# A change to a kernel

A Trainium2 kernel in raw Bass. Each change is traced through the code before it is run; then its result is given, and at the end why.

## The inputs

From the reference program:

~~~python
kernel_name = 'mk_decoder_postln_d2_seqx_r4_266c80'
~~~

The reference program's inputs, by name, type and shape:

~~~text
x: float32 [16, 128, 256]
ctx_1024: float32 [16, 128, 256]
L0_attn_q: float32 [256]
L0_attn_k: float32 [256]
L0_attn_log_decay: float32 [16]
L0_attn_norm_weight: float32 [256]
L0_attn_o_w: float32 [256, 256]
L0_xattn_Wq: float32 [256, 256]
L0_xattn_bq: float32 [256]
L0_xattn_Wk: float32 [256, 256]
L0_xattn_bk: float32 [256]
L0_xattn_Wv: float32 [256, 256]
L0_xattn_bv: float32 [256]
L0_xattn_Wo: float32 [256, 256]
L0_xattn_bo: float32 [256]
L0_ffn_w_gate: float32 [704, 256]
L0_ffn_w_up: float32 [704, 256]
L0_ffn_w_down: float32 [256, 704]
L1_attn_gamma1: float32 [256]
L1_attn_beta1: float32 [256]
L1_attn_wq: float32 [256, 16, 16]
L1_attn_wk: float32 [256, 16, 16]
L1_attn_wv: float32 [256, 16, 16]
L1_attn_wo: float32 [16, 16, 256]
L1_attn_w1: float32 [256, 1024]
L1_attn_b1: float32 [1024]
L1_attn_w2: float32 [1024, 256]
L1_attn_b2: float32 [256]
L1_xattn_Wq: float32 [256, 256]
L1_xattn_bq: float32 [256]
L1_xattn_Wk: float32 [256, 256]
L1_xattn_bk: float32 [256]
L1_xattn_Wv: float32 [256, 256]
L1_xattn_bv: float32 [256]
L1_xattn_Wo: float32 [256, 256]
L1_xattn_bo: float32 [256]
L1_ffn_gate_w: float32 [256, 8]
L1_ffn_gate_b: float32 [8]
L1_ffn_w1: float32 [8, 256, 512]
L1_ffn_b1: float32 [8, 512]
L1_ffn_w2: float32 [8, 512, 256]
L1_ffn_b2: float32 [8, 256]
~~~

## The kernel

This version passes the check below. Parts that the changes do not touch are left out, as marked.

~~~python
from contextlib import ExitStack
import numpy as np
import concourse.bass as bass
from concourse import mybir
ALU = mybir.AluOpType
ACT = mybir.ActivationFunctionType
AX = mybir.AxisListType
F32 = mybir.dt.float32
U32 = mybir.dt.uint32
P = 128
B = 16
D = 256
H = 16
DH = D // H
NS = 4
# ... lines 16 to 18 left out
FH = F0 // 2
F1 = 1024
F1C = F1 // P
E = 8
EH = 512
EHC = EH // P
EW_N = 2 * EH + EHC * D + EHC
# ... lines 26 to 36 left out
VO = 24
BATCHES = [range(0, 12), range(12, 16)]
REGION = [len(b) * P for b in BATCHES]
TILES = [2 * len(b) + E - 1 for b in BATCHES]
NTMAX = max(TILES)
NEW = 2
ZROWS = 2048
LAG = 24.0
HOP = 0.15
# ... lines 46 to 55 left out
    at, out = 0, {}
# ... lines 57 to 61 left out
    def __init__(self, at, prior, full, out, also=0):
        self.at, self.prior, self.full, self.out, self.also = at, prior, full, out, also
class Banks:
    def __init__(self):
        self.full, self.out = [0] * 8, [0] * 8
# ... lines 67 to 81 left out
        self.banks, self.lo, self.hi, self.at = banks, lo, hi, lo
    def take(self, n=1, tiled=False):
        at = self.at if self.at + n <= self.hi else self.lo
        self.at = at + n
        return self.banks.use(at, n, tiled)
# ... lines 87 to 89 left out
    def wait_ge(self, sem, value):
        if value > self.passed.get(sem.name, 0):
            self.passed[sem.name] = value
            self.e.wait_ge(sem, value)
# ... lines 94 to 100 left out
APPLY = (0, [("D", 0.45)])
# ... lines 102 to 178 left out
def plan_weights(u, take):
# ... lines 180 to 186 left out
    for kc in range(F0C):
        u["wdn", kc] = take()
        if kc % 2:
            yield 0.5, [("A", 0.8)]
    yield "done", "weights"
def plan_router(U, take):
    for b, samples in enumerate(BATCHES):
        for n in samples:
            u = U[n]
            yield "need", ("sample", n)
            u["x6T"] = take()
            yield 0.22, [("A", 0.4)]
            u["lg"] = take()
            yield 0.45, [("D", 0.7), ("A", 0.3)]
            yield 0, [("D", 2.0)]
# ... lines 202 to 240 stand in the diff
    ready = [LAG * s for s in range(len(slots))] + [0.0] * (len(others) + 1)
    free, done, stuck, order = {"PE": 0.0}, {}, {}, []
    live = set(range(len(parts)))
    while live:
        if not any(s in live for s in range(len(slots))):
            tail()
        able = [p for p in live if p not in stuck]
        first = min((p for p in able if p != last), key=lambda p: ready[p], default=last)
        if last in able and (first == last or ready[first] > free["PE"] + SLACK):
            if first == last or ready[last] <= max(free["PE"], ready[first]):
                first = last
        piece = next(parts[first], None)
        if piece is None:
            order.append(first)
            live.discard(first)
        elif piece[0] == "need":
            if piece[1] in done:
                ready[first] = max(ready[first], done[piece[1]])
            else:
                stuck[first] = piece[1]
        elif piece[0] == "done":
            done[piece[1]] = ready[first]
            for p in [p for p in stuck if stuck[p] == piece[1]]:
                ready[p] = max(ready[p], ready[first])
                del stuck[p]
        else:
            order.append(first)
            at = ready[first]
            if piece[0]:
                at = free["PE"] = max(free["PE"], at) + piece[0]
            for who, busy in piece[1]:
# ... lines 272 to 278 stand in the diff
    R, nR = spans(ROWS)
    C, nC = spans(COLS)
    T, nT = spans(CONST)
    banks = Banks()
# ... lines 283 to 286 left out
    U, M, WU = [{} for n in range(B)], [{} for b in BATCHES], {}
    start_fill = back.take()
    order = order_of([plan_slot(U, front.take, s) for s in range(NS)],
                     [plan_weights(WU, side_take), plan_router(U, side_take)], plan_moe(U, M, side_take),
                     lambda: side.__setitem__(0, whole))
    with ExitStack() as ctx:
# ... lines 293 to 296 left out
        def sems(name, n=NS):
            return [sem(f"{name}{i}") for i in range(n)]
# ... lines 299 to 308 left out
        ident = k_("ident")
# ... lines 310 to 314 left out
        XA, XB, Z, Y, AT = (sb(name, NS, D) for name in ("XA", "XB", "Z", "Y", "AT"))
        XT = sb("XT", NS, 2, P)
        cT = sb("cT", NS, 2, P)
        VS = sb("VS", NS, VP)
        PT = [sb(f"PT{s}", 2048) for s in range(NS)]
# ... lines 320 to 322 left out
        X6 = sb("X6", B, D)
        x6T = sb("x6T", 2, P)
        b2m = sb("b2m", D)
        gT = sb("gT", P)
        EW = [sb(f"EW{i}", EW_N) for i in range(NEW)]
        XS = [sb(f"XS{i}", D) for i in range(2)]
        XST = [sb(f"XST{i}", 2, P) for i in range(2)]
        HM = [sb(f"HM{i}", EHC, P) for i in range(2)]
        YB = [sb(f"YB{i}", D) for i in range(2)]
        G = [sb(f"G{i}", D) for i in range(2)]
        mv2 = sb("mv2", B, 9)
# ... lines 334 to 336 left out
        mx8 = sb("mx8", B, 8)
# ... lines 338 to 341 left out
        gates = sb("gates", B, E)
# ... lines 343 to 345 left out
        back_idx = sb("back_idx", B, 2, dtype=U32)
# ... lines 347 to 351 left out
        ps = ctx.enter_context(nc.psum_tensor("ps", [P, 8, 512], F32))
        xs_d = [nc.dram_tensor(f"xs_d{b}", (E * REGION[b] + TILES[b] * P, D), F32, kind="Internal").ap()
                for b in range(len(BATCHES))]
        ys_d = [nc.dram_tensor(f"ys_d{b}", (TILES[b] * P, D), F32, kind="Internal").ap()
                for b in range(len(BATCHES))]
        filled, emptied = sems("filled", 8), sems("emptied", 8)
        ld_col, ld_cst, ld_row, ld_dn, ld_b2 = (sem("ld_" + n) for n in ("col", "cst", "row", "dn", "b2"))
        ld_w, ld_gu, ld_xT, ld_x, ld_c = sems("ld_w", 3), sems("ld_gu", 2), sems("ld_xT"), sems("ld_x"), sems("ld_c")
        ld_e, ld_xs = sems("ld_e", NEW), sems("ld_xs", 2)
        stored, zeroed = sem("stored"), sem("zeroed")
        memsets, lam_exp, par_qk, oT_ready, lam_ready = (sem(n) for n in (
            "memsets", "lam_exp", "par_qk", "oT_ready", "lam_ready"))
        (scanned, squared, ss_ready, rs_ready, var_ready, root_ready, normed, turned, roped, with_bo, xn_ready,
         abs_ready, xq_ready, silu_ready, hy_ready, hq_ready, ones_ready, k1_ready, twice_ready,
         gelu_ready) = (sems(n) for n in (
# ... lines 367 to 369 left out
        wxn_ready, wabs_ready, wy_ready, wq_even, wq_odd = (sem(n) for n in (
            "wxn_ready", "wabs_ready", "wy_ready", "wq_even", "wq_odd"))
        lg_ready, pr_ready, mask_ready, idx_ready, tab_ready, back_ready, var6, root6, out_ready = (sem(n) for n in (
            "lg_ready", "pr_ready", "mask_ready", "idx_ready", "tab_ready", "back_ready", "var6", "root6", "out_ready"))
        scattered, ys_stored = sems("scattered", len(BATCHES)), sems("ys_stored", 2)
        gathered, joined = sems("gathered", 2), sems("joined", 2)
        vector_step = sem("vector_step")
        def v3(ap, n):
            return ap.rearrange("p (a b) -> p a b", b=n)
        def bc(ap, *shape):
            return ap.to_broadcast([ap.shape[0], *shape])
        def slot(n):
            return n % NS
        def turn(n):
            return n // NS
        def norm_count(n, k):
            return turn(n) * NLN + k + 1
# ... lines 387 to 407 left out
        spare = X6[:, :, :].rearrange("p a b -> p (a b)")
        raw = [(EW[0][:, 0:F0C * D], F0C * D), (EW[1][:, 0:F0C * D], F0C * D), (spare[:, 0:2 * F0], 2 * F0)]
        wq_tmp = [spare[:, 1408 + 1024 * i:1408 + 1024 * (i + 1)] for i in range(2)]
        ws = spare[:, 3456:3456 + 192].rearrange("p (a b c) -> p a b c", a=2, b=3)
        wq_parts = [(i, lo, min(512, n - lo)) for i, (_, n) in enumerate(raw) for lo in range(0, n, 512)]
        gu_ready = WU["wgu", 1, 1, 1]
        dn_ready = WU["wdn", F0C - 1]
# ... lines 415 to 420 stand in the diff
        def mm(k, o, pairs):
            for i, (a, b) in enumerate(pairs):
                last = k.e.matmul(o, a, b, start=(i == 0), stop=(i == len(pairs) - 1))
            return last
        def pe_transpose(k, u, src, n=2):
            for c in range(n):
                last = k.e.transpose(ps[:, u.at, c * P:(c + 1) * P], src[:, c * P:(c + 1) * P], ident)
            last.then_inc(filled[u.at], 1)
        def pe_scores(k, pair, lhsT, rhs, rows_):
            for c in range(NC):
                for n in range(NR):
                    lane, at = slice(n * HR, n * HR + rows_), pair[n // 2].at + n % 2
                    last = k.e.matmul(ps[:, at, c * P:(c + 1) * P], lhsT[lane, c * P:(c + 1) * P],
                                      rhs[lane, c * P:(c + 1) * P], start=True, stop=True)
                    if c == NC - 1:
                        last.then_inc(filled[at], 1)
        def pe_attention(k, n, a, X, rope):
# ... lines 438 to 445 left out
            k.wait_ge(ld_c[s], 16 * (turn(n) + 1))
            k.wait_ge(ld_w[1 + a], 16)
            mm(k, ps[:, u.at, :], [(cT[:, s, c, :], wkv[:, c, :]) for c in range(2)]).then_inc(filled[u.at], 1)
# ... lines 449 to 452 left out
            mm(k, ps[:, u.at, 0:D], [(XT[:, s, c, :], wq[:, c, :]) for c in range(2)]).then_inc(filled[u.at], 1)
# ... lines 454 to 457 left out
            for name, made, src in (("kT", "kv", rowsK(s)), ("qT", "q", rowsQ(s))):
                u, x = u_[name, a], u_[made, a]
                claim(k, u)
                if rope:
                    k.wait_ge(roped[s], turn(n) * 2 + (name == "qT") + 1)
# ... lines 463 to 489 left out
            for i in range(H):
# ... lines 491 to 494 left out
                last = k.e.matmul(ps[:, u.at, i * VO:i * VO + P], PT[s][:, i * P:(i + 1) * P],
# ... lines 496 to 514 left out
        def pe_sample(k, n):
# ... lines 516 to 536 left out
            for j in range(2):
# ... lines 538 to 541 left out
                for m in range(2):
                    last = mm(k, ps[:, u.at + m, 0:FH],
# ... lines 544 to 550 left out
            for i in range(F0C):
                last = k.e.transpose(ps[0:kw[i], u.at + i // 4, (i % 4) * P:(i % 4 + 1) * P],
# ... lines 553 to 555 left out
            u, x, hT = u_["dn"], u_["hqT"], v3(PT[s][:, 0:F0C * P], P)
# ... lines 557 to 571 left out
            for m in range(2):
                last = mm(k, ps[:, u.at, m * P:(m + 1) * P], [(q1[:, c, m * P:(m + 1) * P], XT[:, s, c, :])
# ... lines 574 to 583 left out
            for c in range(2):
                last = k.e.matmul(o[:, c, :], AT[:, s, c * P:(c + 1) * P], V1(s)[:, c, :], start=True, stop=True)
# ... lines 586 to 592 left out
            for c in range(2):
                last = k.e.matmul(o[:, c, :], qpT(s)[:, c, :], S1(s)[:, c, :], start=True, stop=True)
# ... lines 595 to 609 left out
            w1, w2, hT = v3(w("w1"), F1), v3(w("w2"), D), v3(half(s, 0), P)
            for m in range(2):
# ... lines 612 to 614 left out
                for j in range(4):
                    lo = (4 * m + j) * P
                    last = mm(k, ps[:, u.at, j * P:(j + 1) * P], [(w1[:, c, lo:lo + P], XT[:, s, c, :])
                                                                 for c in range(2)])
                last.then_inc(filled[u.at], 1)
# ... lines 620 to 625 left out
            mm(k, ps[:, u.at, 0:D], [(hT[:, m, :], w2[:, m, :]) for m in range(F1C)]).then_inc(filled[u.at], 1)
# ... lines 627 to 629 left out
        def pe_weights(k):
            for part in wq_parts:
                yield
            for i in range(2):
                rows6 = v3(raw[i][0], D)
                for c in range(2):
                    for j in range(2):
# ... lines 637 to 640 left out
                        for m in range(3 * j, 3 * j + 3):
                            last = k.e.transpose(ps[:, u.at, (m - 3 * j) * P:(m - 3 * j) * P + kw[m]],
                                                 rows6[0:kw[m], m, c * P:(c + 1) * P], ident[0:kw[m], 0:kw[m]])
                        last.then_inc(filled[u.at], 1)
                    yield
            rows2 = v3(raw[2][0], F0)
            for m in range(F0C):
# ... lines 648 to 651 left out
                for i in range(2):
                    last = k.e.transpose(ps[0:kw[m], u.at, i * P:(i + 1) * P], rows2[:, i, m * P:m * P + kw[m]], ident)
                last.then_inc(filled[u.at], 1)
                if m % 2:
                    yield
        def pe_router(k):
            wg3 = v3(w("gate"), E)
            for n in range(B):
# ... lines 660 to 663 left out
                pe_transpose(k, u, X6[:, n, :])
                yield
                u, x = u_["lg"], u_["x6T"]
                claim(k, u)
                k.wait_ge(emptied[x.at], x.out)
                mm(k, ps[:, u.at, 0:E], [(x6T[:, c, :], wg3[:, c, :]) for c in range(2)]).then_inc(filled[u.at], 1)
# ... lines 670 to 672 left out
                claim(k, u)
                k.wait_ge(mask_ready, n + 1)
                k.e.matmul(ps[:, u.at, 0:E], k_("before"), mask[:, :], start=True, stop=True)
# ... lines 676 to 734 stand in the diff
            k.wait_ge(par_qk, 1)
            k.wait_ge(ld_cst, 16)
            k.e.matmul(ps[:, u.at, 0:2], k_("block"), par[:, 0:2], start=True, stop=True).then_inc(filled[u.at], 1)
        def dve_stats(k, v, src, var):
            e = k.e
            k.after(k.step(e.bn_stats(v[:, 0:6], src)))
            k.after(k.step(e.bn_aggr(v[:, 6:8], v[:, 0:6])))
            return e.tensor_scalar(v[:, 8:9], v[:, 7:8], var, None, ALU.add)
        def dve_norm_stats(k, s, src, eps=1e-5):
            dve_stats(k, stat[:, s, :], src, eps).then_inc(var_ready[s], 1)
        def dve_norm(k, n, ln, src, dst):
# ... lines 746 to 748 left out
            k.e.tensor_scalar(dst, src, v[:, 6:7], v[:, 7:8], ALU.subtract, ALU.mult).then_inc(normed[s], 1)
        def dve_fp4_head(k, src, n, tmp, small, xn_sem):
# ... lines 751 to 756 left out
            e.tensor_tensor(v3(tmp[:, 0:n], DH), v3(src, DH), bc(ri.unsqueeze(2), m, DH), ALU.mult).then_inc(xn_sem, 1)
# ... lines 758 to 765 left out
        def dve_attention(k, n, a, X, rope, xout):
# ... lines 767 to 774 left out
            e.tensor_tensor(VS[:, s, 0:H * (DH + 1)].rearrange("p (h d) -> p h d", h=H)[:, :, 0:DH],
                            v3(ps[:, u.at, D:2 * D], DH), v3(bkv[:, D:2 * D], DH), ALU.add).then_inc(emptied[u.at], 1)
# ... lines 777 to 780 left out
            e.tensor_tensor(dst, v3(ps[:, u.at, 0:D], DH), v3(bq, DH), ALU.add).then_inc(emptied[u.at], 1)
            yield
            if rope:
                cosb = bc(k_("cos").unsqueeze(1), H, DH)
                for i, (src, to, made) in enumerate(((AT, rowsK, "kv"), (Z, rowsQ, "q"))):
# ... lines 786 to 790 left out
                    k.wait_ge(turned[s], turn(n) * 2 + i + 1)
                    e.tensor_tensor(dst, dst, v3(Y[:, s, :], DH), ALU.add).then_inc(roped[s], 1)
# ... lines 793 to 916 left out
            e.tensor_tensor(Z[:, s, :], ps[:, u.at, 0:D], r("b2"), ALU.add).then_inc(emptied[u.at], 1)
# ... lines 918 to 941 left out
        def dve_router(k):
            e = k.e
            for n in range(B):
# ... lines 945 to 951 left out
                e.tensor_scalar(lg[:, :], lg[:, :], gm[:, 0:1], None, ALU.subtract).then_inc(lg_ready, 1)
# ... lines 953 to 962 left out
                e.tensor_tensor(mask[:, :], sel[:, n, 0, :], sel[:, n, 1, :], ALU.add).then_inc(mask_ready, 1)
# ... lines 964 to 970 left out
                e.tensor_tensor(base[:, b, :], ps[:, u.at, E:2 * E], run, ALU.add).then_inc(emptied[u.at], 1)
# ... lines 972 to 977 left out
        def dve_table(k, b):
            e, nt, lo, hi = k.e, TILES[b], BATCHES[b][0], BATCHES[b][-1] + 1
            c, end, shift, region = cnt[:, 0, :], cnt[:, 1, :], cnt[:, 2, :], k_(f"region{b}")
            hit, tiles = below[0:1, 0:nt, :], k_("tiles")[0:1, 0:nt]
            owner, gone, rows_ = (tcol[0:1, i, 0:nt] for i in range(3))
            u = U[hi - 1]["rank"]
            k.wait_ge(emptied[u.at], u.out)
            k.after(k.step(e.tensor_tensor(c, base[:, b, :], region, ALU.subtract)))
            k.after(k.step(e.tensor_scalar(c, c, 1.0 / P, 0.5 - 0.5 / P, ALU.mult, ALU.add)))
            k.after(k.step(e.tensor_scalar(c, c, ROUND, None, ALU.add)))
            k.after(k.step(e.tensor_scalar(c, c, ROUND, None, ALU.subtract)))
            k.after(k.step(e.tensor_tensor_scan(end, ones[:, 0:E], c, 0.0, ALU.mult, ALU.add)))
            k.after(k.step(e.tensor_tensor(hit, bc(end[0:1, :].unsqueeze(1), nt, E), bc(tiles.unsqueeze(2), nt, E),
                                           ALU.is_le)))
            k.after(k.step(e.tensor_reduce(owner, hit, AX.X, ALU.add)))
            k.after(k.step(e.tensor_tensor(hit, hit, bc(c[0:1, :].unsqueeze(1), nt, E), ALU.mult)))
            k.after(k.step(e.tensor_reduce(gone, hit, AX.X, ALU.add)))
            k.after(k.step(e.tensor_tensor(rows_, tiles, gone, ALU.subtract)))
            k.after(k.step(e.scalar_tensor_tensor(out=rows_, in0=owner, scalar=float(REGION[b] // P), in1=rows_,
                                                  op0=ALU.mult, op1=ALU.add)))
            if b:
                at = first_tile[b]
                for i in range(2):
                    k.wait_ge(ld_xs[i], 16 * ((at + 1 - i) // 2))
                for i in range(NEW):
                    k.wait_ge(ld_e[i], 16 * ((at + NEW - 1 - i) // NEW))
            k.after(k.step(e.tensor_scalar(tab[0:1, 0, 0:nt], rows_, float(P), None, ALU.mult)))
            e.tensor_scalar(tab[0:1, 1, 0:nt], owner, float(E - 1), float(P), ALU.min, ALU.mult).then_inc(tab_ready, 1)
            spot = below[:, :, :].rearrange("p a b -> p (a b)")[:, 0:(hi - lo) * 2 * E].rearrange(
                "p (n i e) -> p n i e", i=2, e=E)
            k.after(k.step(e.tensor_tensor(shift, end, c, ALU.subtract)))
            k.after(k.step(e.scalar_tensor_tensor(out=shift, in0=shift, scalar=float(P), in1=region, op0=ALU.mult,
                                                  op1=ALU.subtract)))
            for n in range(lo, hi):
                moved = k.step(e.tensor_tensor(spot[:, n - lo, :, :], sel[:, n, :, :], bc(shift.unsqueeze(1), 2, E),
                                               ALU.mult))
            k.after(moved)
            k.after(k.step(e.tensor_reduce(tcol[:, :, :].rearrange("p a b -> p (a b)")[:, 0:(hi - lo) * 2],
                                           spot.rearrange("p n i e -> p (n i) e"), AX.X, ALU.add)))
            k.after(k.step(e.tensor_tensor(posf[:, lo:hi, :], posf[:, lo:hi, :],
# ... lines 1018 to 1076 stand in the diff
            k.after(k.step(e.tensor_scalar(lam[:, :], lam[:, :], 1.0, None, ALU.add)))
            e.reciprocal(lam[:, :], lam[:, :]).then_inc(lam_ready, 1)
            k.wait_ge(ld_col, 16)
            e.tensor_tensor(par[:, 0:2], c_("q"), c_("k"), ALU.mult).then_inc(par_qk, 1)
# ... lines 1081 to 1083 left out
            k.after(k.step(e.tensor_tensor(par[:, 4:6], par[:, 2:4], c_("nw"), ALU.mult)))
            k.wait_ge(ld_w[0], 16)
            for c in range(2):
                e.tensor_scalar(oT[:, c, :], oT[:, c, :], par[:, 4 + c:5 + c], None, ALU.mult).then_inc(oT_ready, 1)
        def act_copy(k, u, dst):
            k.wait_ge(filled[u.at], u.full)
            k.e.copy(dst, v3(ps[:, u.at, 0:D], P)).then_inc(emptied[u.at], 1)
# ... lines 1091 to 1093 left out
        def act_attention(k, n, a, rope):
# ... lines 1095 to 1104 left out
            e.activation(KT(s), ps[:, u.at, :], ACT.Identity, scale=k_("kkeep"),
                         bias=k_("kminus")).then_inc(emptied[u.at], 1)
            u = u_["qT", a]
            k.wait_ge(filled[u.at], u.full)
            e.copy(QT(s), ps[:, u.at, :]).then_inc(emptied[u.at], 1)
# ... lines 1110 to 1113 left out
            e.copy(QT(s), ps[:, u.at, :]).then_inc(emptied[u.at], 1)
# ... lines 1115 to 1127 left out
        def act_turn_affine(k, n, j):
            s, u = slot(n), U[n]["nT", j]
            k.wait_ge(filled[u.at], u.full)
            for c in range(2):
                ins = k.e.activation(XT[:, s, c, :], ps[:, u.at, c * P:(c + 1) * P], ACT.Identity,
                                     scale=c_("gamma")[:, c:c + 1], bias=c_("beta")[:, c:c + 1])
            ins.then_inc(emptied[u.at], 1)
        def act_sample(k, n):
            e, s, u_ = k.e, slot(n), U[n]
            sq = v3(KB[s][:, 0:2 * P], P)
            for c in range(2):
                k.wait_ge(emptied[start_fill.at], start_fill.out)
                k.wait_ge(scanned[s], turn(n) * 2 + c + 1)
# ... lines 1141 to 1161 left out
            u, hT = u_["hqT"], v3(PT[s][:, 0:F0C * P], P)
# ... lines 1163 to 1165 left out
            e.copy(hT[0:kw[5], 5, :], ps[0:kw[5], u.at + 1, P:2 * P]).then_inc(emptied[u.at], 1)
# ... lines 1167 to 1173 left out
            k.wait_ge(k1_ready[s], turn(n) + 1)
            k.wait_ge(ones_ready[s], turn(n) + 1)
            e.copy(V1(s)[:, :, 0:P], v3(ps[:, u.at, D:2 * D], P)).then_inc(emptied[u.at], 1)
# ... lines 1177 to 1185 left out
            hT = v3(half(s, 0), P)
            for m in range(2):
                u = u_["w1", m]
                k.wait_ge(filled[u.at], u.full)
                for j in range(4):
                    i = 4 * m + j
                    ins = e.activation(hT[:, i, :], ps[:, u.at, j * P:(j + 1) * P], ACT.Gelu, bias=c_("b1")[:, i:i + 1])
                ins.then_inc(emptied[u.at], 1)
# ... lines 1194 to 1200 left out
        def act_weights(k):
# ... lines 1202 to 1204 left out
            for i in range(2):
                for c in range(2):
                    for j in range(2):
# ... lines 1208 to 1210 left out
                        k.e.copy(wgu[:, c, at:at + tot], ps[:, u.at, 0:tot]).then_inc(emptied[u.at], 1)
                    yield
            for i in range(F0C):
                u = WU["wdn", i]
                k.wait_ge(filled[u.at], u.full)
                k.e.copy(wdn[0:kw[i], i, :], ps[0:kw[i], u.at, 0:D]).then_inc(emptied[u.at], 1)
                if i % 2:
                    yield
        def act_router(k):
            for n in range(B):
                act_copy(k, U[n]["x6T"], x6T[:, :, :])
                yield
                k.wait_ge(lg_ready, n + 1)
                k.e.activation(pr[:, :], lg[:, :], ACT.Exp).then_inc(pr_ready, 1)
# ... lines 1225 to 1266 stand in the diff
            k.e.activation(lam[:, :], c_("ld"), ACT.Exp, scale=-1.0).then_inc(lam_exp, 1)
        def pool_root(k, v):
            return k.e.tensor_tensor(v[:, 7:8], v[:, 8:9], mhalf[:, :], ALU.pow)
        def pool_norm(k, n, ln):
            s = slot(n)
            k.wait_ge(var_ready[s], norm_count(n, ln))
            pool_root(k, stat[:, s, :]).then_inc(root_ready[s], 1)
        def pool_attention(k, n, a, X, rope):
            e, s, u_ = k.e, slot(n), U[n]
            yield
            x = u_["xT", a]
            k.wait_ge(emptied[x.at], x.out)
            e.tensor_tensor(X[:, s, :], X[:, s, :], r("bo" + "02"[a]), ALU.add).then_inc(with_bo[s], 1)
            yield
            if rope:
                sinb, hf = k_("sin"), DH // 2
                for i, (rows_, made) in enumerate(((AT, "kv"), (Z, "q"))):
# ... lines 1284 to 1286 left out
                    if i:
                        k.wait_ge(roped[s], turn(n) * 2 + 1)
                    for to, frm in ((0, hf), (hf, 0)):
                        ins = e.tensor_tensor(tmp[:, :, to:to + hf], src[:, :, frm:frm + hf],
                                              bc(sinb[:, to:to + hf].unsqueeze(1), H, hf), ALU.mult)
                    ins.then_inc(turned[s], 1)
# ... lines 1293 to 1302 left out
        def pool_sample(k, n):
# ... lines 1304 to 1306 left out
            k.wait_ge(ss_ready[s], turn(n) + 1)
# ... lines 1308 to 1317 left out
            for j in range(2):
                h = v3(KB[s][:, j * FH:(j + 1) * FH], DH)
                y, m = v3(half(s, j)[:, 512:512 + FH], DH), FH // DH
                k.wait_ge(hy_ready[s], turn(n) * 2 + j + 1)
                e.tensor_tensor(h, y, bc(sm[:, s, j, 1, 0:m].unsqueeze(2), m, DH), ALU.mult).then_inc(hq_ready[s], 1)
# ... lines 1323 to 1339 left out
            e.tensor_tensor(XB[:, s, :], XB[:, s, :], XA[:, s, :], ALU.add).then_inc(twice_ready[s], 1)
# ... lines 1341 to 1348 left out
        def pool_weights(k):
            for i, (f, lo, width) in enumerate(wq_parts):
                if i % 2:
# ... lines 1352 to 1354 left out
                    k.e.tensor_tensor(part, y, bc(ws[:, 1, 1, 0:m].unsqueeze(2), m, DH), ALU.mult).then_inc(wq_odd, 1)
                yield
            for piece in range(4 + F0C // 2):
                yield
        def pool_router(k):
            for n in range(B):
                b = batch_of[n]
                yield
                yield
                yield
                k.wait_ge(zeroed, 16 * len(zero_parts))
                k.wait_ge(idx_ready, n + 1)
                for i in range(2):
# ... lines 1368 to 1410 stand in the diff
            e.memset(ones[:, :], 1.0).then_inc(memsets, 1)
            e.memset(VS[:, :, :], 0.0).then_inc(memsets, 1)
            k.wait_ge(memsets, 3)
            e.memset(VS[:, :, 0:H * (DH + 1)].rearrange("p t (h d) -> p t h d", h=H)[:, :, :, DH],
# ... lines 1415 to 1417 left out
        def rows_of(ap, n):
            return ap[n * P:(n + 1) * P, :]
        zero_parts = [(b, lo, min(ZROWS, E * REGION[b] + TILES[b] * P - lo)) for b in range(len(BATCHES))
                      for lo in range(0, E * REGION[b] + TILES[b] * P, ZROWS)]
        def sp_xT(k, n):
            k.e.dma_start(Y[:, slot(n), :], rows_of(xTg, n)).then_inc(ld_xT[slot(n)], 16)
        def sp_rows(k, n):
            k.e.dma_start(XA[:, slot(n), :], rows_of(xg, n)).then_inc(ld_x[slot(n)], 16)
        def sp_ctx(k, n):
            k.e.dma_start(cT[:, slot(n), :, :].rearrange("p a b -> p (a b)"), rows_of(cTg, n)).then_inc(ld_c[slot(n)], 16)
# ... lines 1428 to 1445 left out
        def sp_sample(k, n):
# ... lines 1447 to 1451 left out
            if n == 0:
                u = WU["wdn", F0C - 1]
                k.wait_ge(filled[u.at], u.full)
                k.e.dma_start(b2m[0:E, :], moe_b2).then_inc(ld_b2, 16)
# ... lines 1456 to 1475 left out
        def sp_tile_rows(k, at):
            b, j = tile_of[at]
            k.wait_ge(tab_ready, b + 1)
            k.wait_ge(scattered[b], 32 * len(BATCHES[b]))
            if at >= 2:
                b0, j0 = tile_of[at - 2]
                u = M[b0]["xT", j0]
                k.wait_ge(filled[u.at], u.full)
            v = k.e.value_load(tab[0:1, 0, j:j + 1], min_val=0, max_val=E * REGION[b] + (TILES[b] - 1) * P)
            k.e.dma_start(XS[at % 2][:, :], xs_d[b][bass.ds(v, P), :]).then_inc(ld_xs[at % 2], 16)
        def sp_tile_weights(k, at):
            b, j = tile_of[at]
            k.wait_ge(tab_ready, b + 1)
            if at >= NEW:
                b0, j0 = tile_of[at - NEW]
                u = M[b0]["y", j0]
                k.wait_ge(filled[u.at], u.full)
            v = k.e.value_load(tab[0:1, 1, j:j + 1], min_val=0, max_val=(E - 1) * P)
            k.e.dma_start(EW[at % NEW][:, :], moe_w[bass.ds(v, P), :]).then_inc(ld_e[at % NEW], 16)
        def sp_tile_store(k, at):
            b, j = tile_of[at]
# ... lines 1497 to 1538 stand in the diff
            e.dma_start(col[:, :], cols).then_inc(ld_col, 16)
            sp_xT(k, 0)
            e.dma_start(cst[:, :], const).then_inc(ld_cst, 16)
            e.dma_start(wall[:, 0:w0], wts[:, 0:w0]).then_inc(ld_w[0], 16)
# ... lines 1543 to 1554 left out
            for b, lo, n in zero_parts:
                e.dma_start(xs_d[b][lo:lo + n, :], zeros[0:n, :]).then_inc(zeroed, 16)
# ... lines 1557 to 1586 left out
        def _(e):
# ... lines 1588 to 1590 left out
            k.wait_ge(stored, 16 * B)
# ... lines 1592 to 1654 left out
~~~

## The check

Each version is built for the chip and then run in the instruction-level simulator with its race detector on. The run must end, and the outputs must be finite and agree with the reference within bounds. A version can fail by a data race, a semaphore race, a deadlock, NaN or inf, wrong values, a read of memory that it has not written, or a refusal by the build. The simulator fills memory that was never written with NaN and refuses most reads of bytes that still belong to an earlier tile.

## Change 1, to the kernel above

~~~diff
--- before.py
+++ after.py
@@ -202,39 +202,56 @@
             u["rank"] = take()
             yield 0.45, [("D", 1.2), ("P", 2.0)]
         yield "done", ("batch", b)
+def moe_turns():
+    for b, samples in enumerate(BATCHES):
+        gated, past = list(samples), list(BATCHES[b - 1]) if b else []
+        yield "table", b, 0
+        for j in range(TILES[b] + 2):
+            if j < TILES[b]:
+                yield "turn", b, j
+            if 1 <= j <= TILES[b]:
+                yield "up", b, j - 1
+            if j >= 2:
+                yield "down", b, j - 2
+            if 1 <= j <= len(gated):
+                yield "bias", b, gated[j - 1]
+            if j < len(gated):
+                yield "gates", b, gated[j]
+            if 1 <= j <= len(past):
+                yield "join", b - 1, past[j - 1]
+            if j < len(past):
+                yield "fetch", b - 1, past[j]
+            if 1 <= j <= len(past):
+                yield "finish", b - 1, past[j - 1]
+    for what in ("fetch", "join", "finish"):
+        for n in BATCHES[-1]:
+            yield what, len(BATCHES) - 1, n
 def plan_moe(U, M, take):
-    for b, samples in enumerate(BATCHES):
-        yield "need", ("batch", b)
-        m, nt = M[b], TILES[b]
-        gated = list(samples)
-        past = list(BATCHES[b - 1]) if b else []
-        yield 0, [("D", 3.0), ("L", 5.0)]
-        for j in range(nt + 2):
-            if j < nt:
-                m["xT", j] = take()
-                yield 0.25, [("D", 0.4)]
-            if 1 <= j <= nt:
-                m["h", j - 1] = take()
-                yield 1.8, [("A", 1.4)]
-            if j >= 2:
-                m["y", j - 2] = take()
-                yield 1.75, [("D", 0.4)]
-            if gated:
-                u = U[gated.pop(0)]
-                u["gT"] = take()
-                yield 0.11, [("A", 0.3)]
-                u["b2"] = take()
-                yield 0.45, [("D", 0.45)]
-            if past:
-                past.pop(0)
-                yield from plan_combine()
-        yield 0, [("L", 3.0)]
-    for n in BATCHES[-1]:
-        yield from plan_combine()
-def plan_combine():
-    yield 0, [("P", 1.0), ("L", 3.0)]
-    yield 0, [("D", 1.75), ("P", 0.6)]
-    yield APPLY
+    for what, b, x in moe_turns():
+        if what == "table":
+            yield "need", ("batch", b)
+            yield 0, [("D", 4.0), ("L", 4.0)]
+        elif what == "turn":
+            M[b]["xT", x] = take()
+            yield 0.25, [("D", 0.4)]
+        elif what == "up":
+            M[b]["h", x] = take()
+            yield 1.8, [("A", 1.4)]
+        elif what == "down":
+            M[b]["y", x] = take()
+            yield 1.75, [("D", 0.4)]
+        elif what == "gates":
+            U[x]["gT"] = take()
+            yield 0.11, [("A", 0.3)]
+        elif what == "bias":
+            U[x]["b2"] = take()
+            yield 0.45, [("D", 0.45)]
+        elif what == "fetch":
+            yield 0, [("P", 2.0)]
+        elif what == "join":
+            yield 0, [("D", 1.75), ("P", 0.6)]
+        else:
+            yield 0, [("D", 0.45)]
 def order_of(slots, others, filler, tail):
     parts = [*slots, *others, filler]
     last = len(parts) - 1
@@ -272,7 +289,8 @@
                 at = max(at + HOP, free.get(who, 0.0)) + busy
                 if who != "L":
                     free[who] = at
-            ready[first] = at + HOP
+            waits = first != last or any(who == "L" for who, busy in piece[1])
+            ready[first] = at + HOP if waits else free["PE"]
     return order
 def decoder_kernel(nc, xg, xTg, cTg, wts, w4gu, w4dn, rows, cols, const, moe_w, moe_b2, zeros, out):
     W, nW = spans(WCOLS)
@@ -415,6 +433,11 @@
         batch_of = {n: b for b, samples in enumerate(BATCHES) for n in samples}
         tile_of = [(b, j) for b in range(len(BATCHES)) for j in range(TILES[b])]
         first_tile = [sum(TILES[:b]) for b in range(len(BATCHES))]
+        def rows_back(b, n, i):
+            if b < len(BATCHES) - 1:
+                return G[i][:, :]
+            j = 2 * (n - BATCHES[b][0]) + i
+            return EW[j // 4][:, j % 4 * D:(j % 4 + 1) * D]
         def claim(k, u):
             for b, n in u.prior.items():
                 k.wait_ge(emptied[b], n)
@@ -676,59 +699,42 @@
                 k.e.matmul(ps[:, u.at, E:2 * E], ones[:, :], mask[:, :], start=True, stop=True).then_inc(
                     filled[u.at], 1)
                 yield
-        def pe_gates(k, n):
-            u = U[n]["gT"]
-            claim(k, u)
-            k.e.transpose(ps[0:E, u.at, 0:P], gates[:, n, :], ident).then_inc(filled[u.at], 1)
-            yield
-            u, x = U[n]["b2"], U[n]["gT"]
-            claim(k, u)
-            k.wait_ge(emptied[x.at], x.out)
-            k.wait_ge(ld_b2, 16)
-            k.e.matmul(ps[:, u.at, 0:D], gT[0:E, :], b2m[0:E, :], start=True, stop=True).then_inc(filled[u.at], 1)
-            yield
         def pe_moe(k):
-            for b, samples in enumerate(BATCHES):
-                m, nt, gated, past = M[b], TILES[b], list(samples), list(BATCHES[b - 1]) if b else []
-                yield
-                for j in range(nt + 2):
-                    at = first_tile[b] + j
-                    if j < nt:
-                        u = m["xT", j]
-                        claim(k, u)
-                        k.wait_ge(ld_xs[at % 2], 16 * (at // 2 + 1))
-                        pe_transpose(k, u, XS[at % 2])
-                        yield
-                    if 1 <= j <= nt:
-                        u, x, i = m["h", j - 1], m["xT", j - 1], (at - 1) % NEW
-                        w1, xT = v3(EW[i][:, 0:2 * EH], EH), XST[(at - 1) % 2]
-                        claim(k, u)
-                        k.wait_ge(emptied[x.at], x.out)
-                        k.wait_ge(ld_e[i], 16 * ((at - 1) // NEW + 1))
-                        for c4 in range(EHC):
-                            last = mm(k, ps[:, u.at, c4 * P:(c4 + 1) * P],
-                                      [(w1[:, c, c4 * P:(c4 + 1) * P], xT[:, c, :]) for c in range(2)])
-                        last.then_inc(filled[u.at], 1)
-                        yield
-                    if j >= 2:
-                        u, x, i = m["y", j - 2], m["h", j - 2], (at - 2) % NEW
-                        w2, hT = v3(EW[i][:, 2 * EH:2 * EH + EHC * D], D), HM[(at - 2) % 2]
-                        claim(k, u)
-                        k.wait_ge(emptied[x.at], x.out)
-                        mm(k, ps[:, u.at, 0:D], [(hT[:, c4, :], w2[:, c4, :]) for c4 in range(EHC)]).then_inc(
-                            filled[u.at], 1)
-                        yield
-                    if gated:
-                        yield from pe_gates(k, gated.pop(0))
-                    if past:
-                        past.pop(0)
-                        yield
-                        yield
-                        yield
-                yield
-            for n in BATCHES[-1]:
-                yield
-                yield
+            for what, b, x in moe_turns():
+                m, at = M[b], first_tile[b] + x
+                if what == "turn":
+                    u = m["xT", x]
+                    claim(k, u)
+                    k.wait_ge(ld_xs[at % 2], 16 * (at // 2 + 1))
+                    pe_transpose(k, u, XS[at % 2])
+                elif what == "up":
+                    u, y, i = m["h", x], m["xT", x], at % NEW
+                    w1, xT = v3(EW[i][:, 0:2 * EH], EH), XST[at % 2]
+                    claim(k, u)
+                    k.wait_ge(emptied[y.at], y.out)
+                    k.wait_ge(ld_e[i], 16 * (at // NEW + 1))
+                    for c4 in range(EHC):
+                        last = mm(k, ps[:, u.at, c4 * P:(c4 + 1) * P],
+                                  [(w1[:, c, c4 * P:(c4 + 1) * P], xT[:, c, :]) for c in range(2)])
+                    last.then_inc(filled[u.at], 1)
+                elif what == "down":
+                    u, y, i = m["y", x], m["h", x], at % NEW
+                    w2, hT = v3(EW[i][:, 2 * EH:2 * EH + EHC * D], D), HM[at % 2]
+                    claim(k, u)
+                    k.wait_ge(emptied[y.at], y.out)
+                    mm(k, ps[:, u.at, 0:D], [(hT[:, c4, :], w2[:, c4, :]) for c4 in range(EHC)]).then_inc(
+                        filled[u.at], 1)
+                elif what == "gates":
+                    u = U[x]["gT"]
+                    claim(k, u)
+                    k.e.transpose(ps[0:E, u.at, 0:P], gates[:, x, :], ident).then_inc(filled[u.at], 1)
+                elif what == "bias":
+                    u, y = U[x]["b2"], U[x]["gT"]
+                    claim(k, u)
+                    k.wait_ge(emptied[y.at], y.out)
+                    k.wait_ge(ld_b2, 16)
+                    k.e.matmul(ps[:, u.at, 0:D], gT[0:E, :], b2m[0:E, :], start=True, stop=True).then_inc(
+                        filled[u.at], 1)
                 yield
         def pe_start(k):
             u = start_fill
@@ -1018,59 +1024,43 @@
                                            v3(tcol[:, :, :].rearrange("p a b -> p (a b)")[:, 0:(hi - lo) * 2], 2),
                                            ALU.add)))
             e.tensor_copy(back_idx[:, lo:hi, :], posf[:, lo:hi, :]).then_inc(back_ready, 1)
-        def dve_gates(k, n):
-            yield
-            b, u = batch_of[n], U[n]["b2"]
-            k.wait_ge(filled[u.at], u.full)
-            k.wait_ge(scattered[b], 32 * len(BATCHES[b]))
-            k.e.tensor_tensor(X6[:, n, :], X6[:, n, :], ps[:, u.at, 0:D], ALU.add).then_inc(emptied[u.at], 1)
-            yield
-        def dve_combine(k, n):
-            e, x = k.e, X6[:, n, :]
-            yield
-            for i in range(2):
-                k.wait_ge(gathered[i], 16 * (n + 1))
-                u = U[n]["b2"]
-                k.wait_ge(emptied[u.at], u.out)
-                if i:
-                    k.wait_ge(joined[0], n + 1)
-                e.scalar_tensor_tensor(out=x, in0=G[i][:, :], scalar=mx8[:, n, i:i + 1], in1=x, op0=ALU.mult,
-                                       op1=ALU.add).then_inc(joined[i], 1)
-            k.wait_ge(joined[1], n + 1)
-            dve_stats(k, mv2[:, n, :], x, 1e-5).then_inc(var6, 1)
-            yield
-            v = mv2[:, n, :]
-            k.wait_ge(root6, n + 1)
-            e.tensor_scalar(x, x, v[:, 6:7], v[:, 7:8], ALU.subtract, ALU.mult).then_inc(out_ready, 1)
-            yield
         def dve_moe(k):
-            for b, samples in enumerate(BATCHES):
-                m, nt, gated, past = M[b], TILES[b], list(samples), list(BATCHES[b - 1]) if b else []
-                dve_table(k, b)
-                yield
-                for j in range(nt + 2):
-                    at = first_tile[b] + j
-                    if j < nt:
-                        u = m["xT", j]
-                        k.wait_ge(filled[u.at], u.full)
-                        k.e.tensor_copy(XST[at % 2][:, :, :], v3(ps[:, u.at, 0:D], P)).then_inc(emptied[u.at], 1)
-                        yield
-                    if 1 <= j <= nt:
-                        yield
-                    if j >= 2:
-                        u = m["y", j - 2]
-                        k.wait_ge(filled[u.at], u.full)
-                        if at >= 4:
-                            k.wait_ge(ys_stored[at % 2], 16 * ((at - 2) // 2))
-                        k.e.tensor_copy(YB[at % 2][:, :], ps[:, u.at, 0:D]).then_inc(emptied[u.at], 1)
-                        yield
-                    if gated:
-                        yield from dve_gates(k, gated.pop(0))
-                    if past:
-                        yield from dve_combine(k, past.pop(0))
-                yield
-            for n in BATCHES[-1]:
-                yield from dve_combine(k, n)
+            e = k.e
+            for what, b, x in moe_turns():
+                m, at = M[b], first_tile[b] + x
+                if what == "table":
+                    dve_table(k, b)
+                elif what == "turn":
+                    u = m["xT", x]
+                    k.wait_ge(filled[u.at], u.full)
+                    e.tensor_copy(XST[at % 2][:, :, :], v3(ps[:, u.at, 0:D], P)).then_inc(emptied[u.at], 1)
+                elif what == "down":
+                    u = m["y", x]
+                    k.wait_ge(filled[u.at], u.full)
+                    if at >= 2:
+                        k.wait_ge(ys_stored[at % 2], 16 * (at // 2))
+                    e.tensor_copy(YB[at % 2][:, :], ps[:, u.at, 0:D]).then_inc(emptied[u.at], 1)
+                elif what == "bias":
+                    u = U[x]["b2"]
+                    k.wait_ge(filled[u.at], u.full)
+                    k.wait_ge(scattered[b], 32 * len(BATCHES[b]))
+                    e.tensor_tensor(X6[:, x, :], X6[:, x, :], ps[:, u.at, 0:D], ALU.add).then_inc(emptied[u.at], 1)
+                elif what == "join":
+                    u, x6 = U[x]["b2"], X6[:, x, :]
+                    k.wait_ge(emptied[u.at], u.out)
+                    for i in range(2):
+                        k.wait_ge(gathered[i], 16 * (x + 1))
+                        if i:
+                            k.wait_ge(joined[0], x + 1)
+                        e.scalar_tensor_tensor(out=x6, in0=rows_back(b, x, i), scalar=mx8[:, x, i:i + 1], in1=x6,
+                                               op0=ALU.mult, op1=ALU.add).then_inc(joined[i], 1)
+                    k.wait_ge(joined[1], x + 1)
+                    dve_stats(k, mv2[:, x, :], x6, 1e-5).then_inc(var6, 1)
+                elif what == "finish":
+                    v, x6 = mv2[:, x, :], X6[:, x, :]
+                    k.wait_ge(root6, x + 1)
+                    e.tensor_scalar(x6, x6, v[:, 6:7], v[:, 7:8], ALU.subtract, ALU.mult).then_inc(out_ready, 1)
+                yield
         def dve_start(k):
             e, u, oT = k.e, start_fill, v3(w("oT"), D)
             k.wait_ge(lam_exp, 1)
@@ -1225,42 +1215,21 @@
                 yield
                 yield
                 yield
-        def act_gates(k, n):
-            u = U[n]["gT"]
-            k.wait_ge(filled[u.at], u.full)
-            k.e.copy(gT[0:E, :], ps[0:E, u.at, 0:P]).then_inc(emptied[u.at], 1)
-            yield
-            yield
         def act_moe(k):
-            for b, samples in enumerate(BATCHES):
-                m, nt, gated, past = M[b], TILES[b], list(samples), list(BATCHES[b - 1]) if b else []
-                yield
-                for j in range(nt + 2):
-                    at = first_tile[b] + j
-                    if j < nt:
-                        yield
-                    if 1 <= j <= nt:
-                        u, i = m["h", j - 1], (at - 1) % NEW
-                        k.wait_ge(filled[u.at], u.full)
-                        for c4 in range(EHC):
-                            lo = 2 * EH + EHC * D + c4
-                            ins = k.e.activation(HM[(at - 1) % 2][:, c4, :], ps[:, u.at, c4 * P:(c4 + 1) * P], ACT.Relu,
-                                                 bias=EW[i][:, lo:lo + 1])
-                        ins.then_inc(emptied[u.at], 1)
-                        yield
-                    if j >= 2:
-                        yield
-                    if gated:
-                        yield from act_gates(k, gated.pop(0))
-                    if past:
-                        past.pop(0)
-                        yield
-                        yield
-                        yield
-                yield
-            for n in BATCHES[-1]:
-                yield
-                yield
+            for what, b, x in moe_turns():
+                m, at = M[b], first_tile[b] + x
+                if what == "up":
+                    u = m["h", x]
+                    k.wait_ge(filled[u.at], u.full)
+                    for c4 in range(EHC):
+                        lo = 2 * EH + EHC * D + c4
+                        ins = k.e.activation(HM[at % 2][:, c4, :], ps[:, u.at, c4 * P:(c4 + 1) * P], ACT.Relu,
+                                             bias=EW[at % NEW][:, lo:lo + 1])
+                    ins.then_inc(emptied[u.at], 1)
+                elif what == "gates":
+                    u = U[x]["gT"]
+                    k.wait_ge(filled[u.at], u.full)
+                    k.e.copy(gT[0:E, :], ps[0:E, u.at, 0:P]).then_inc(emptied[u.at], 1)
                 yield
         def act_start(k):
             k.wait_ge(ld_col, 16)
@@ -1368,43 +1337,23 @@
                     k.e.indirect_dma_start(xs_d[b], bass.IndirectOffsetOnAxis(ap=idx[:, n, i:i + 1], axis=0),
                                            X6[:, n, :], None).then_inc(scattered[b], 16)
                 yield
-        def pool_combine(k, n):
-            b = batch_of[n]
-            done = first_tile[b] + TILES[b]
-            k.wait_ge(back_ready, b + 1)
-            k.wait_ge(ys_stored[0], 16 * ((done + 1) // 2))
-            k.wait_ge(ys_stored[1], 16 * (done // 2))
-            for i in range(2):
-                if n:
-                    k.wait_ge(joined[i], n)
-                k.e.indirect_dma_start(G[i][:, :], None, ys_d[b],
-                                       bass.IndirectOffsetOnAxis(ap=back_idx[:, n, i:i + 1], axis=0)).then_inc(
-                    gathered[i], 16)
-            yield
-            k.wait_ge(var6, n + 1)
-            pool_root(k, mv2[:, n, :]).then_inc(root6, 1)
-            yield
-            yield
         def pool_moe(k):
-            for b, samples in enumerate(BATCHES):
-                nt, gated, past = TILES[b], list(samples), list(BATCHES[b - 1]) if b else []
-                yield
-                for j in range(nt + 2):
-                    if j < nt:
-                        yield
-                    if 1 <= j <= nt:
-                        yield
-                    if j >= 2:
-                        yield
-                    if gated:
-                        gated.pop(0)
-                        yield
-                        yield
-                    if past:
-                        yield from pool_combine(k, past.pop(0))
-                yield
-            for n in BATCHES[-1]:
-                yield from pool_combine(k, n)
+            for what, b, x in moe_turns():
+                if what == "fetch":
+                    done = first_tile[b] + TILES[b]
+                    k.wait_ge(back_ready, b + 1)
+                    k.wait_ge(ys_stored[0], 16 * ((done + 1) // 2))
+                    k.wait_ge(ys_stored[1], 16 * (done // 2))
+                    for i in range(2):
+                        if 0 < x < BATCHES[-1][0]:
+                            k.wait_ge(joined[i], x)
+                        k.e.indirect_dma_start(rows_back(b, x, i), None, ys_d[b],
+                                               bass.IndirectOffsetOnAxis(ap=back_idx[:, x, i:i + 1], axis=0)).then_inc(
+                            gathered[i], 16)
+                elif what == "join":
+                    k.wait_ge(var6, x + 1)
+                    pool_root(k, mv2[:, x, :]).then_inc(root6, 1)
+                yield
         def pool_start(k):
             e = k.e
             e.memset(mhalf[:, :], -0.5).then_inc(memsets, 1)
@@ -1497,42 +1446,25 @@
             u = M[b]["y", j]
             k.wait_ge(emptied[u.at], u.out)
             k.e.dma_start(rows_of(ys_d[b], j), YB[at % 2][:, :]).then_inc(ys_stored[at % 2], 16)
-        def sp_combine(k, n):
-            yield
-            yield
-            k.wait_ge(out_ready, n + 1)
-            k.e.dma_start(rows_of(out, n), X6[:, n, :]).then_inc(stored, 16)
-            yield
         def sp_moe(k):
-            for b, samples in enumerate(BATCHES):
-                nt, gated, past = TILES[b], list(samples), list(BATCHES[b - 1]) if b else []
-                for j in range(2):
-                    sp_tile_rows(k, first_tile[b] + j)
-                for j in range(NEW):
-                    sp_tile_weights(k, first_tile[b] + j)
-                yield
-                for j in range(nt + 2):
-                    at = first_tile[b] + j
-                    if j < nt:
-                        if j + 2 < nt:
-                            sp_tile_rows(k, at + 2)
-                        yield
-                    if 1 <= j <= nt:
-                        yield
-                    if j >= 2:
-                        if j - 2 + NEW < nt:
-                            sp_tile_weights(k, at - 2 + NEW)
-                        sp_tile_store(k, at - 2)
-                        yield
-                    if gated:
-                        gated.pop(0)
-                        yield
-                        yield
-                    if past:
-                        yield from sp_combine(k, past.pop(0))
-                yield
-            for n in BATCHES[-1]:
-                yield from sp_combine(k, n)
+            for what, b, x in moe_turns():
+                at = first_tile[b] + x
+                if what == "table":
+                    for j in range(2):
+                        sp_tile_rows(k, at + j)
+                    for j in range(NEW):
+                        sp_tile_weights(k, at + j)
+                elif what == "turn":
+                    if x + 2 < TILES[b]:
+                        sp_tile_rows(k, at + 2)
+                elif what == "down":
+                    if x + NEW < TILES[b]:
+                        sp_tile_weights(k, at + NEW)
+                    sp_tile_store(k, at)
+                elif what == "finish":
+                    k.wait_ge(out_ready, x + 1)
+                    k.e.dma_start(rows_of(out, x), X6[:, x, :]).then_inc(stored, 16)
+                yield
         def sp_start(k):
             e = k.e
             w0, w1_ = W["oT"][1], W["o0"][1]
~~~

### Trace

1. The diff, hunk by hunk.
- `moe_turns()` is new: one list of (what, b, x). `plan_moe` walks it, taking banks for xT, h, y, gT, b2.
- `order_of`: `ready[first]` becomes `free["PE"]` for the filler's pieces without "L".
- `rows_back(b, n, i)` is new: G[i] for batch 0, a quarter of EW[0] or EW[1] for batch 1.
- `pe_moe`, `dve_moe`, `act_moe`, `pool_moe`, `sp_moe` walk the same list; the separate gates and combine helpers go. Semaphores named in them: filled, emptied, ld_xs, ld_e, ld_b2, scattered, ys_stored, back_ready, gathered, joined, var6, root6, out_ready, stored.
- The `fetch` branch waits on joined only under `if 0 < x < BATCHES[-1][0]`.
- The closing loop runs all fetches of the last batch, then all joins, then all finishes.

2. Do the plan and the five engines stay in step? `order.append(first)` runs once per timed piece and once when the generator ends. Each turn in `plan_moe` yields one timed piece, and "need" appends nothing. Each engine generator has one `yield` per turn at loop level. For batch 0: TILES[0] = 2*12+7 = 31, so j runs 0 to 32; for batch 1: 15, j 0 to 16. The streams agree in count, all from `moe_turns()`.

3. Can the new order deadlock? For a turn at, PE waits `ld_xs`, loaded by sp at the table or two turns earlier. "up" x follows "turn" x; "down" x follows "up" x. The sp branch "down" waits `filled` of y at x before loading EW for at+2, and PE issues that y in the same turn. "bias" x comes one j after "gates" x, and takes emptied of gT from ACT's earlier turn. "join" x on Pool waits `var6` ≥ x+1, issued by DVE's join of the same turn, which waits a gather of an earlier fetch. Every wait points to the same or an earlier turn; the changed `ready` estimate moves whole turns relative to other parts while keeping one common order. No cycle appears.

4. Is gT overwritten while the previous bias matmul reads it? At j, "bias" j-1 precedes "gates" j. PE issues the bias matmul, then the transpose; ACT's copy into gT waits `filled` of that transpose. The Trainium skill's TensorE page says matmuls start and complete in program order, so the transpose's increment follows the read.

5. XST, HM, YB indexing. The old code used at = first+j and, for "down", index (at-2); at%2 is the same parity. The old guard `at >= 4` with `16 * ((at - 2) // 2)` becomes `at >= 2` with `16 * (at // 2)` with the tile's own number. For at = 2: ys_stored[0] ≥ 16; for at = 45: ys_stored[1] ≥ 352, 22 stores of tiles 1 to 43. Correct.

6. Batch 0's combine inside batch 1. j = 0: fetch 0. j = 1: join 0, fetch 1, finish 0. j = 12: join 11, finish 11; all fit below 17. Fetch 1 waits joined[0] ≥ 1 and joined[1] ≥ 1, so G[i] is free and only one gather per `gathered[i]` is outstanding. The first ys wait: done = 31, so ys_stored[0] ≥ 256 and ys_stored[1] ≥ 240. Tile 31's copy into YB[1] itself waits ys_stored[1] ≥ 240, so no later store can help to meet that count. Tile 32 similarly waits 256.

7. Are the new EW destinations free? Sample 12 has j = 0 and 1, so EW[0] columns 0:256 and 256:512; sample 15 has j = 6 and 7, EW[1] columns 512:1024. EW_N is 1024 + 1024 + 4 = 2052, so the slices fit. Before the writes Pool waits done = 46: ys_stored[0] ≥ 368 and ys_stored[1] ≥ 368. These cover stores of all 46 tiles, each after its y was emptied, and so after PE's reads of w1 and w2 and the weight loads that PE awaited. No later `sp_tile_weights` exists. The eight slices are disjoint. Closed by `k.wait_ge(ys_stored[1], 16 * (done // 2))`.

8. Does dropping the joined wait leave anything else unguarded? For x = 12 to 15 the condition `0 < x < 12` is false. Slot reuse needs no wait since the slices differ. But the wait also kept one gather at a time on each semaphore. Pool issues, without waiting for any completion:
- x = 12: gathered[0] += 16, gathered[1] += 16;
- x = 13, 14, 15: the same again.
So four DMAs are in flight on gathered[0] and four on gathered[1]. Before them each stands at 192: Pool's join turn for 11 waited `var6` ≥ 12, which follows both gathers of 11.

9. What does DVE wait for? At join 12: `k.wait_ge(gathered[i], 16 * (x + 1))`, that is 208; then 224, 240, 256. The value 208 is meant to say that gather 12 landed. The DMA page of the Trainium skill says a DMA counts up by single increments from its 16 engines, and that with two DMAs in flight on one semaphore a wait can pass on the later one's increments before the earlier has landed; one semaphore per in-flight slot is its rule. Here 10 increments from gather 12 and 6 from gather 13 reach 208, with six shares of EW[0][:, 0:256] still missing.

10. Does being on one queue rescue this? The same page says completion is not ordered across the 16 engines, and that two DMAs on one queue are not ordered by it. No other wait stands between: DVE's join reads `rows_back(12, 12, 0)` directly after the 208 wait; `joined[0]` orders only DVE with itself. Only the last value, 256, demands all four. So three of the four waits on each semaphore can be met by different increments. The data consequence would be an unordered read of EW, behind the same wait.

11. Elsewhere several DMAs on one semaphore, such as `scattered[b]`, `zeroed` and `stored`, are awaited only at their totals: `32 * len(BATCHES[b])`, `16 * len(zero_parts)`, `16 * B`. `ld_xs` and `ld_e` have one load outstanding per slot, guarded by filled of the tile two before. The gathers of the last batch are the odd ones out.

12. The tail after the joins: root6 is raised for 12 to 15 by Pool in order, DVE finishes each after `root6` ≥ x+1, sp stores after `out_ready`. mv2 rows differ per sample, so the interleaving harms nothing.

13. Weighing: order, banks, EW space and tile counts hold. The fault is the group of four gathers per `gathered[i]` with partial waits at 208, 224 and 240, present on every schedule that issues fetch 13 before gather 12 completes, and nothing forbids that. The first report is expected at the semaphore wait, ahead of the data race that it implies. The remaining doubt is whether the detector treats same-queue gathers as ordered. The forecast is a semaphore race.

Verdict before the run: it fails with a semaphore race (chance of passing: 20 in 100).

### Result

The version failed with a semaphore race.

~~~text
SemaphoreRace: DVE (I-9453) waits for semaphore $247 gathered0 >= 208, which can be met by Pool (I-11919) (incremented it to 208) and also by Pool (I-11937) (incremented it to 256): on hardware the wait may pass after either.
~~~

## Trying a fix

Steps 8 to 10 found it: on `gathered0`, DVE's 208 for sample 12 is met by that gather (I-11919) or by a later one counted to 256 (I-11937). Every last-batch join must wait for the full total, `16 * B`, as step 11's total-only waits do.

~~~diff
--- before.py
+++ after.py
@@ -1050,5 +1050,5 @@
                     k.wait_ge(emptied[u.at], u.out)
                     for i in range(2):
-                        k.wait_ge(gathered[i], 16 * (x + 1))
+                        k.wait_ge(gathered[i], 16 * (x + 1 if b < len(BATCHES) - 1 else B))
                         if i:
                             k.wait_ge(joined[0], x + 1)
~~~

The last-batch joins now wait for 256, which needs all sixteen gathers on that semaphore, so 208, 224 and 240 disappear. Pool issues all four fetches before its first tail join and they wait on no tail join, so no cycle arises. The 192 wait stays safe: Pool's `var6` wait puts fetch 12 after it. No semaphore or space is added; the remaining risk is a fault hidden by the first. Chance of passing: 88 in 100.

The patched version passed the check.

The run confirms that waiting for the total ends the report and that the check finds no second fault behind it; the patched version was not run on a chip. It cures the fault but adds more order than needed: DVE's joins of samples 12 to 14 can no longer read a slice while a later sample's gather on that slice's semaphore is in flight. The fetches still go ahead together. "must wait for the full total" is too strong: a semaphore per last-batch sample, raised by both its gathers and awaited at 32, would do.

## Why change 1 failed

A wait for a count of DMA increments is safe from an increment that it did not count only if that increment is ordered after the wait or after the increments counted. By the Trainium skill's DMA page, a DMA's 16 engines finish independently, so issue order on Pool supplies neither. Before the change, `k.wait_ge(joined[i], n)` did: DVE raised `joined[i]` only after its own wait on `gathered[i]`. On a chip DVE could read an EW slice before its gather has landed, so the fault would do harm (not run); the page reports stale reads of this kind on trn2.

The trace in hindsight. The forecast before the run was right, and by the real cause; steps 8 to 10 decided it. Step 1 is false where it says "a quarter of EW[0] or EW[1]": a slice is 256 of 2052 columns, about an eighth, as step 7's own numbers show. Step 10 miswrites a call: sample 12 is in batch 1, so DVE reads `rows_back(1, 12, 0)`, not `rows_back(12, 12, 0)`; its argument does not depend on that. The result settles step 13's doubt for this wait: the detector does not take the increments of these same-queue gathers on `gathered0` as ordered. The early EW read of step 10 is the same fault's consequence; the patched version's wait for 256 removes it.

To carry over. When a change gives DMAs separate destinations and drops the wait that kept them one at a time, check whether they still share a completion semaphore: where nothing orders those in flight together, a wait below their total does not prove that a given one has landed.
